# A change to a kernel

A Trainium2 kernel in raw Bass. Each change is traced through the code before it is run; then its result is given, and at the end why.

## The inputs

From the reference program:

~~~python
kernel_name = 'mk_sandwich_d1_jaxref_r2_a587f1'
~~~

The reference program's inputs, by name, type and shape:

~~~text
L0_attn_x: float32 [2, 8192, 512]
L0_attn_W_alpha_w: float32 [512, 512]
L0_attn_W_alpha_b: float32 [512]
L0_attn_W_B_w: float32 [512, 512]
L0_attn_W_B_b: float32 [512]
L0_attn_W_C_w: float32 [512, 512]
L0_attn_W_C_b: float32 [512]
L0_attn_D_param: float32 [512]
L0_attn_ln_w: float32 [512]
L0_attn_ln_b: float32 [512]
L0_ffn_weight: float32 [512, 512]
~~~

## The kernel

This version passes the check below. Parts that the changes do not touch are left out, as marked.

~~~python
from contextlib import ExitStack
import numpy as np
import concourse.bass as bass
from concourse import mybir
ALU = mybir.AluOpType
ACT = mybir.ActivationFunctionType
F32 = mybir.dt.float32
F16 = mybir.dt.float16
AX_X = mybir.AxisListType.X
RMAX = bass.bass_isa.ReduceOp.max
P = 128
EPS = 1e-5
ROUND = 1.5 * 2.0 ** 23
TINY = 1e-30
W_TOP = 2.0 ** 14
N_SCALE = 2.0 ** 11
Z_SCALE = 2.0 ** 10
H_TOP = 2.0 ** 15
LAG_N = 1
LAG_T1 = 2
LAG_D = 4
LAG_AU = 5
LAG_SPLIT = 6
LAG_Y = 9
LAG_Z = 10
LAG_Q = 11
LAG_F = 12
ROUND_BEATS = 16
def gated_scan_ternary_block(nc, x, Wa, ba, WB, bB, WC, bC, D, lw, lb, FW, ident, signs, out):
    B, T, DM = x.shape
    C = DM // P
    G = 4
    TILES = B * T // P
    GT = G * P
    assert B == 2 and C == 4 and DM == 512 and T % (2 * GT) == 0 and C == G
    assert TILES % ROUND_BEATS == 0
    SQ = float(np.sqrt(DM))
    HAD = float(np.float32(1.0 / np.sqrt(DM)))
    XS, DXS, OS, SS = ROUND_BEATS, 8, 4, 16
    with ExitStack() as ctx:
        def sb(name, shape, dt=F32):
            return ctx.enter_context(nc.sbuf_tensor(name, shape, dt))
        def bank(name):
            return ctx.enter_context(nc.psum_tensor(name, [P, DM], F32))
        def sem(name):
            return ctx.enter_context(nc.semaphore(name))
        WaT = sb("WaT", [P, 2, C, DM], F16)
        WBT = sb("WBT", [P, 2, C, DM], F16)
        WCT = sb("WCT", [P, 2, C, DM], F16)
# ... lines 50 to 52 left out
        I128 = sb("I128", [P, P])
        I16 = sb("I16", [P, P], F16)
        ones = sb("ones", [P, P])
        Dbc = sb("Dbc", [P, DM])
# ... lines 57 to 99 left out
        Wa_raw, WB_raw = hf[:, 0, :, :], hf[:, 1, :, :]
        Wa_l, WB_l = xt[:, XS - 2 * C:XS - C, :], xt[:, XS - C:XS, :]
        WC_raw = sb("WC_raw", [P, C, DM])
        FW_raw = sb("FW_raw", [P, C, DM])
        WC_s = WB_l
        lwb = ob[:, 0, :]
        lbb = ob[:, 1, :]
        junk = ob[:, 3, :]
        cols = sb("cols", [P, 24, C])
# ... lines 109 to 112 left out
        TA, TB, AL, UU, YY, XH, FF, TS = [bank(n) for n in ("TA", "TB", "AL", "UU", "YY", "XH", "FF", "TS")]
        turns = (TS, FF)
        TQ = TS[:, 0:DM // 2].bitcast(F16)
        x_loaded = [sem(f"x_loaded{n}") for n in range(XS)]
        stored = [sem(f"stored{n}") for n in range(OS)]
        wa_loaded = [sem(f"wa_loaded{j}") for j in range(C)]
        wb_loaded = [sem(f"wb_loaded{j}") for j in range(C)]
        (row_loaded, d_loaded, wc_loaded, fw_loaded, memset_done,
         prep_v, wl_done, w_scaled, w_turned, w_hi, w_lo, squares_done, norms_done, top_done, wc_hi,
         bnx_done, aggx_done, tx_done, powx_done, nbx_done, r1_done, er_done, gr_done, n1_done,
         T1_done, hi1_done, lo1_done, AL_done, U_done, sig_done, uev_done, scan_done,
         hhi_done, hlo_done, dx_done, db_done, Y_done, yev_done, bny_done, aggy_done, ty_done, powfy_done,
         x1_done, bnz_done, cy_done, aggz_done, tz_done, powz_done, nbz_done, z_done,
         bf1_done, bf2_done, T2_done, hi2_done, lo2_done, XH_done, amax_done, step_done,
         recip_done, q_done, q16_done, T3_done, qT_done, F_done, fev_done, bnf_done, aggf_done, tf_done,
         nbf_done, fin_done, final_done) = [sem(n) for n in (
            "row_loaded", "d_loaded", "wc_loaded", "fw_loaded", "memset_done",
            "prep_v", "wl_done", "w_scaled", "w_turned", "w_hi", "w_lo", "squares_done", "norms_done", "top_done", "wc_hi",
            "bnx_done", "aggx_done", "tx_done", "powx_done", "nbx_done", "r1_done", "er_done", "gr_done", "n1_done",
            "T1_done", "hi1_done", "lo1_done", "AL_done", "U_done", "sig_done", "uev_done", "scan_done",
# ... lines 133 to 136 left out
            "nbf_done", "fin_done", "final_done")]
        def wait(eng, s, count):
            if not isinstance(count, int) or count > 0:
                eng.wait_ge(s, count)
        def live(k0, tile):
            return not isinstance(k0, int) or 0 <= k0 + tile < TILES
        def beats(eng, beat, before, last=LAG_F + 1):
            for s in range(ROUND_BEATS):
                if s in before:
                    before[s]()
                beat(0, s)
            with eng.Fori(ROUND_BEATS, TILES - ROUND_BEATS + 1, ROUND_BEATS) as k0:
                for s in range(ROUND_BEATS):
                    beat(k0, s)
            for s in range(last):
                beat(TILES, s)
        def rows(k0, n):
            half = n // (2 * G)
            return (n // G) % 2, k0 * (P // 2) + half * GT + (n % G) * P
        block = ctx.enter_context(nc.Block())
        ready = {}
        @block.vector
        def _(dve):
            count = [0]
            def step(ins):
                count[0] += 1
                ins.then_inc(prep_v, 1)
                dve.wait_ge(prep_v, count[0])
            def rows_of(first, loaded, W_raw, W_l, badd, b_in, b_out, rm, wi, sa, name):
                for j in range(C):
                    dve.wait_ge(loaded[j], 16)
                    step(nc.vector.scalar_tensor_tensor(out=junk, in0=W_raw[:, j, :], scalar=1.0, in1=lbb,
                                                        op0=ALU.mult, op1=ALU.mult, accum_out=badd[:, j:j + 1]))
                    dve.wait_ge(wl_done, first + j + 1)
                    nc.vector.tensor_reduce(rm[:, j:j + 1], W_l[:, j, :], AX_X, ALU.max, apply_absolute_value=True)
                step(nc.vector.tensor_tensor(b_out, badd, b_in, ALU.add))
                step(nc.vector.tensor_scalar(rm, rm, TINY, None, ALU.max))
                step(nc.vector.reciprocal(wi, rm))
                step(nc.vector.tensor_scalar(wi, wi, W_TOP, None, ALU.mult))
                ready[name] = count[0]
                step(nc.vector.tensor_scalar(sa, rm, 1.0 / W_TOP, 1.0 / N_SCALE, ALU.mult, ALU.mult))
            def low_parts(first, WT):
                for j in range(C):
                    dve.wait_ge(w_hi, first + j + 1)
                    nc.vector.tensor_tensor(WT[:, 1, :, j * P:(j + 1) * P],
                                            turns[j % 2][:, :].rearrange("p (c n) -> p c n", c=C),
                                            WT[:, 0, :, j * P:(j + 1) * P], ALU.subtract).then_inc(w_lo, 1)
            def state_scales():
                dve.wait_ge(wc_loaded, 2 * 16)
                step(nc.vector.tensor_scalar(ab, bBp, -1.0, None, ALU.mult))
                step(nc.vector.tensor_tensor(ab, ab, bBp, ALU.max))
                dve.wait_ge(norms_done, 1)
                step(nc.vector.tensor_tensor(nrm, nrm, rmB, ALU.mult))
                step(nc.vector.scalar_tensor_tensor(out=sig, in0=nrm, scalar=SQ * 1.001, in1=ab,
                                                    op0=ALU.mult, op1=ALU.add))
                step(nc.vector.tensor_scalar(sig, sig, T / H_TOP, TINY, ALU.mult, ALU.max))
                ready["sig"] = count[0]
                step(nc.vector.reciprocal(isig, sig))
                step(nc.vector.tensor_tensor(su, saB, isig, ALU.mult))
                step(nc.vector.tensor_tensor(bu, bBp, isig, ALU.mult))
                ready["su"] = count[0]
            def wc_scale():
                dve.wait_ge(w_hi, 3 * C)
                step(nc.vector.tensor_reduce(top, WC_s.rearrange("p c d -> p (c d)"), AX_X, ALU.max,
                                             apply_absolute_value=True))
                ready["top"] = count[0]
                dve.wait_ge(top_done, 1)
                step(nc.vector.tensor_scalar(gtop, gtop, TINY, None, ALU.max))
                step(nc.vector.reciprocal(ginv, gtop))
                step(nc.vector.tensor_scalar(ginv, ginv, W_TOP, None, ALU.mult))
                step(nc.vector.tensor_scalar(Gp, gtop, 1.0 / W_TOP, None, ALU.mult))
                ready["ginv"] = count[0]
            def wc_low():
                dve.wait_ge(wc_hi, 1)
                step(nc.vector.scalar_tensor_tensor(out=WCT[:, 1, :, :].rearrange("p c d -> p (c d)"),
                                                    in0=WC_s.rearrange("p c d -> p (c d)"), scalar=ginv,
                                                    in1=WCT[:, 0, :, :].rearrange("p c d -> p (c d)"),
                                                    op0=ALU.mult, op1=ALU.subtract))
                ready["WC"] = count[0]
            def tern_scales():
                dve.wait_ge(fw_loaded, 2 * 16)
                step(nc.vector.tensor_reduce(asum, FW_raw[:, :, :], AX_X, ALU.add, apply_absolute_value=True))
                step(nc.vector.tensor_scalar(sc, asum, 1.0 / DM, 1e-5, ALU.mult, ALU.max))
                step(nc.vector.tensor_scalar(hp, sc, 0.5, None, ALU.mult))
                step(nc.vector.tensor_scalar(hn, sc, -0.5, None, ALU.mult))
                step(nc.vector.tensor_scalar(swc, sc, HAD / Z_SCALE, None, ALU.mult))
            def tern(j):
                step(nc.vector.tensor_scalar(junk, FW_raw[:, j, :], hn[:, j:j + 1], None, ALU.is_lt))
                step(nc.vector.scalar_tensor_tensor(out=FW_raw[:, j, :], in0=FW_raw[:, j, :], scalar=hp[:, j:j + 1],
                                                    in1=junk, op0=ALU.is_gt, op1=ALU.subtract))
                ready["tern", j] = count[0]
            def diagonal():
                for j in range(C):
                    step(nc.vector.tensor_scalar(swbc[:, j * P:(j + 1) * P], I128[:, :], swc[:, j:j + 1],
                                                 None, ALU.mult))
                ready["diag"] = count[0]
            def tern_first():
                tern_scales()
                tern(0)
                tern(1)
            def tern_rest():
                tern(2)
                tern(3)
                diagonal()
            dve.wait_ge(row_loaded, 5 * 16)
            rows_of(0, wa_loaded, Wa_raw, Wa_l, baw, ba_c, bap, rmA, wiA, saA, "A")
            rows_of(C, wb_loaded, WB_raw, WB_l, bBw, bB_c, bBp, rmB, wiB, saB, "B")
            before = {2: lambda: low_parts(0, WaT), 3: lambda: low_parts(C, WBT), 4: state_scales,
                      6: wc_scale, 8: wc_low, 9: tern_first, 10: tern_rest}
            def beat(k0, s):
                y, z, p, f, a = s - LAG_Y, s - LAG_Z, s - LAG_Q, s - LAG_F, s - LAG_SPLIT
                m, d = s - LAG_N, s - LAG_D
                sx, sm, sy, sz, sp_, sf = s % SS, m % SS, y % SS, z % SS, p % SS, f % SS
                sfy = s % SS
                if live(k0, a):
                    par, j = (a // G) % 2, a % G
                    wait(dve, uev_done, k0 + a + 1)
                    wait(dve, sig_done, k0 + a + 1)
# ... lines 255 to 261 left out
                    nc.vector.tensor_tensor_scan(hf[:, par, j, :], al[:, a % 2, :], UU[:, :], start,
                                                 ALU.mult, ALU.add).then_inc(scan_done, 1)
                if live(k0, z):
                    wait(dve, powz_done, k0 + z + 1)
# ... lines 266 to 293 left out
                if live(k0, m):
                    wait(dve, aggx_done, k0 + m + 1)
                    nc.vector.tensor_scalar(ve_x[:, sm, 0:1], mv_x[:, sm, 1:2], 1.0 + EPS, EPS * EPS,
                                            ALU.mult, ALU.add)
                    nc.vector.tensor_scalar(ve_x[:, sm, 1:2], mv_x[:, sm, 1:2], EPS, None,
                                            ALU.add).then_inc(tx_done, 1)
                if live(k0, f):
                    wait(dve, fev_done, k0 + f + 1)
                    nc.vector.bn_stats(st_f[:, sf, :], fb[:, f % 2, :]).then_inc(bnf_done, 1)
                if live(k0, f):
                    wait(dve, bnf_done, k0 + f + 1)
                if live(k0, y):
# ... lines 306 to 309 left out
                    nc.vector.scalar_tensor_tensor(out=yb[:, y % 2, :], in0=YY[:, :], scalar=gr[:, sy, :],
                                                   in1=dx[:, y % DXS, :], op0=ALU.mult,
                                                   op1=ALU.add).then_inc(yev_done, 1)
                if live(k0, f):
                    nc.vector.bn_aggr(mv_f[:, sf, :], st_f[:, sf, :]).then_inc(aggf_done, 1)
# ... lines 315 to 336 left out
                if live(k0, y):
                    wait(dve, aggy_done, k0 + y + 1)
                    nc.vector.tensor_tensor(ve_fy[:, sfy, 1:2], mv_y[:, sy, 1:2], er[:, sy, :],
                                            ALU.add).then_inc(ty_done, 1)
                if live(k0, d):
                    wait(dve, dx_done, k0 + d + 1)
                    wait(dve, r1_done, k0 + d + 1)
                    nc.vector.scalar_tensor_tensor(out=dx[:, d % DXS, :], in0=bCb[:, :], scalar=r1[:, d % SS, :],
                                                   in1=dx[:, d % DXS, :], op0=ALU.mult,
                                                   op1=ALU.add).then_inc(db_done, 1)
                if live(k0, f):
                    wait(dve, powfy_done, k0 + y + 1)
                    nc.vector.scalar_tensor_tensor(out=nb_f[:, sf, :], in0=mv_f[:, sf, 0:1], scalar=rs_fy[:, sfy, 0:1],
                                                   in1=cy[:, sf, :], op0=ALU.mult, op1=ALU.subtract,
                                                   reverse1=True).then_inc(nbf_done, 1)
                if live(k0, s):
                    wait(dve, x_loaded[s % XS], k0 + 16)
                    nc.vector.bn_stats(st_x[:, sx, :], xt[:, s % XS, :]).then_inc(bnx_done, 1)
                if live(k0, z):
                    wait(dve, hi2_done, k0 + z + 1)
# ... lines 357 to 359 left out
                if live(k0, y):
                    wait(dve, powfy_done, k0 + y + 1)
                    nc.vector.scalar_tensor_tensor(out=xt[:, y % XS, :], in0=yb[:, y % 2, :], scalar=rs_fy[:, sfy, 1:2],
                                                   in1=xt[:, y % XS, :], op0=ALU.mult,
                                                   op1=ALU.add).then_inc(x1_done, 1)
                    wait(dve, x1_done, k0 + y + 1)
                    nc.vector.bn_stats(st_z[:, sy, :], xt[:, y % XS, :]).then_inc(bnz_done, 1)
                if live(k0, s):
                    wait(dve, bnx_done, k0 + s + 1)
# ... lines 369 to 375 left out
                if live(k0, y):
                    wait(dve, aggz_done, k0 + y + 1)
                    nc.vector.tensor_scalar(ve_z[:, sy, :], mv_z[:, sy, 1:2], EPS, None, ALU.add).then_inc(tz_done, 1)
            beats(dve, beat, before)
        @block.tensor
        def _(pe):
            def turn(n):
                j = n % C
                if n < 2 * C:
                    pe.wait_ge(w_scaled, n + 1)
                elif n < 3 * C:
                    pe.wait_ge(wc_loaded, 2 * 16)
                else:
                    pe.wait_ge(prep_v, ready["tern", j])
                if n >= 2:
                    pe.wait_ge(w_lo if n - 2 < 2 * C else w_hi, n - 1)
                for c in range(C):
                    if n < 2 * C:
                        src = (Wa_l, WB_l)[n // C][:, j, c * P:(c + 1) * P]
                    elif n < 3 * C:
                        src = WC_raw[:, c, j * P:(j + 1) * P]
                    else:
                        src = FW_raw[:, j, c * P:(c + 1) * P]
                    last = nc.tensor.transpose(turns[n % 2][:, c * P:(c + 1) * P], src, I128[:, :])
                last.then_inc(w_turned, 1)
            def row_turn():
                pe.wait_ge(prep_v, ready["diag"])
                pe.wait_ge(w_hi, 4 * C - 1)
                for j in range(C):
                    last = nc.tensor.matmul(TS[:, j * P:(j + 1) * P], ones[:, :], swbc[:, j * P:(j + 1) * P],
                                            start=True, stop=True)
                last.then_inc(w_turned, 1)
            def turns_of(a, b):
                for n in range(a, b):
                    turn(n)
            def last_turns():
                turns_of(3 * C + 2, 4 * C)
                row_turn()
            pe.wait_ge(row_loaded, 5 * 16)
            pe.wait_ge(memset_done, 4)
            turns_of(0, C)
            before = {3: lambda: turns_of(C, 2 * C), 4: lambda: turns_of(2 * C, 2 * C + 2),
                      5: lambda: turns_of(2 * C + 2, 3 * C), 9: lambda: pe.wait_ge(prep_v, ready["WC"]),
                      10: lambda: turns_of(3 * C, 3 * C + 2), 11: last_turns}
            def project(bk, WT, a, i_par, done):
                for p, (wh, nh) in enumerate(((0, 0), (1, 0), (0, 1))):
                    for c in range(C):
                        last = nc.tensor.matmul(bk[:, :], WT[:, wh, c, (a % G) * P:(a % G + 1) * P],
                                                nT[:, i_par, nh, c, :], start=p == 0 and c == 0,
                                                stop=p == 2 and c == C - 1)
                last.then_inc(done, 1)
            def beat(k0, s):
                n = s - LAG_T1
                if live(k0, n):
                    wait(pe, n1_done, k0 + n + 1)
                    wait(pe, lo1_done, k0 + n)
                    for c in range(C):
                        last = nc.tensor.transpose(TA[:, c * P:(c + 1) * P], n1[:, n % 2, c * P:(c + 1) * P], I128[:, :])
                    last.then_inc(T1_done, 1)
                n = s - LAG_F
                if live(k0, n):
                    wait(pe, qT_done, k0 + n + 1)
                    wait(pe, fev_done, k0 + n)
                    for c in range(C):
                        last = nc.tensor.matmul(FF[:, :], qT[:, n % 2, c * P:(c + 1) * P], ternT[:, c, :],
                                                start=c == 0, stop=c == C - 1)
                    last.then_inc(F_done, 1)
                n = s - LAG_Y
                if live(k0, n):
                    par, i = (n // G) % 2, n % G
                    wait(pe, yev_done, k0 + n)
                    for c in range(C):
                        if i == 0:
                            wait(pe, hlo_done, k0 + n + c + 1)
                        for hh, wh in ((0, 0), (0, 1), (1, 0)):
                            last = nc.tensor.matmul(YY[:, :], hT[:, par, hh, c, i * P:(i + 1) * P], WCT[:, wh, c, :],
                                                    start=c == 0 and hh == wh == 0, stop=c == C - 1 and hh == 1)
                    last.then_inc(Y_done, 1)
                a = s - LAG_AU
                if live(k0, a):
                    if a % G == 0:
                        wait(pe, lo1_done, k0 + a + G)
                    wait(pe, sig_done, k0 + a)
                    project(AL, WaT, a, (a // G) % 2, AL_done)
                n = s - LAG_Q
                if live(k0, n):
                    if isinstance(k0, int) and k0 + n == 0:
                        pe.wait_ge(w_hi, 4 * C + 2)
                    wait(pe, q16_done, k0 + n + 1)
                    wait(pe, qT_done, k0 + n)
                    for c in range(C):
                        last = nc.tensor.transpose(TQ[:, c * P:(c + 1) * P], q16[:, n % 2, c * P:(c + 1) * P], I16[:, :])
                    last.then_inc(T3_done, 1)
                n = s - LAG_Z
                if live(k0, n):
                    wait(pe, bf2_done, k0 + n + 1)
                    wait(pe, lo2_done, k0 + n)
                    for c in range(C):
                        last = nc.tensor.transpose(TB[:, c * P:(c + 1) * P], w2[:, n % 2, c * P:(c + 1) * P], I128[:, :])
                    last.then_inc(T2_done, 1)
                if live(k0, a):
                    wait(pe, scan_done, k0 + a)
                    project(UU, WBT, a, (a // G) % 2, U_done)
                if live(k0, n):
                    wait(pe, lo2_done, k0 + n + 1)
                    wait(pe, q_done, k0 + n)
                    for c in range(C):
                        for hl in range(2):
                            last = nc.tensor.matmul(XH[:, c * P:(c + 1) * P], zT[:, n % 2, hl, c * P:(c + 1) * P],
                                                    S128[:, :], start=hl == 0, stop=hl == 1)
                    last.then_inc(XH_done, 1)
            beats(pe, beat, before)
        @block.scalar
        def _(act):
            def scale_rows(name, W_l, wi):
                act.wait_ge(prep_v, ready[name])
                for j in range(C):
                    nc.scalar.activation(W_l[:, j, :], W_l[:, j, :], ACT.Copy,
                                         scale=wi[:, j:j + 1]).then_inc(w_scaled, 1)
            def squares():
                act.wait_ge(w_scaled, 2 * C)
                for j in range(C):
                    if j:
                        act.wait_ge(squares_done, j)
                    nc.scalar.activation(YY[:, :], WB_l[:, j, :], ACT.Square, scale=1.0 / W_TOP,
                                         accum_out=ssq[:, j:j + 1]).then_inc(squares_done, 1)
            def high_parts(first, WT):
                for j in range(C):
                    act.wait_ge(w_turned, first + j + 1)
                    nc.scalar.activation(WT[:, 0, :, j * P:(j + 1) * P],
                                         turns[j % 2][:, :].rearrange("p (c n) -> p c n", c=C),
                                         ACT.Copy).then_inc(w_hi, 1)
            def state_scaled(a, b):
                act.wait_ge(prep_v, ready["sig"])
                for j in range(a, b):
                    act.wait_ge(w_turned, 2 * C + j + 1)
                    nc.scalar.activation(WC_s[:, j, :], turns[j % 2][:, :], ACT.Copy,
                                         scale=sig[:, j:j + 1]).then_inc(w_hi, 1)
            def wc_high():
                act.wait_ge(prep_v, ready["ginv"])
                nc.scalar.activation(WCT[:, 0, :, :].rearrange("p c d -> p (c d)"),
                                     WC_s.rearrange("p c d -> p (c d)"), ACT.Copy, scale=ginv).then_inc(wc_hi, 1)
            def tern_out(a, b):
                for j in range(a, b):
                    act.wait_ge(w_turned, 3 * C + j + 1)
                    nc.scalar.activation(ternT[:, :, j * P:(j + 1) * P],
                                         turns[j % 2][:, :].rearrange("p (c n) -> p c n", c=C),
                                         ACT.Copy).then_inc(w_hi, 1)
            def last_out():
                tern_out(2, C)
                act.wait_ge(w_turned, 4 * C + 1)
                nc.scalar.activation(swbc[:, :], TS[:, :], ACT.Copy).then_inc(w_hi, 1)
                nc.scalar.activation(I16[:, :], I128[:, :], ACT.Copy).then_inc(w_hi, 1)
            def third():
                high_parts(C, WBT)
                squares()
            act.preload_act_table(ACT.Sigmoid)
            scale_rows("A", Wa_l, wiA)
            high_parts(0, WaT)
            scale_rows("B", WB_l, wiB)
            before = {3: third, 4: lambda: state_scaled(0, 2), 5: lambda: state_scaled(2, C),
                      6: lambda: act.wait_ge(prep_v, ready["su"]), 7: wc_high,
                      10: lambda: tern_out(0, 2), 11: last_out}
            def beat(k0, s):
                a = s - LAG_SPLIT
                if live(k0, a):
                    j = a % G
                    wait(act, U_done, k0 + a + 1)
                    nc.scalar.activation(UU[:, :], UU[:, :], ACT.Identity, bias=bu[:, j:j + 1],
                                         scale=su[:, j:j + 1]).then_inc(uev_done, 1)
                n = s - LAG_T1
                if live(k0, n):
# ... lines 548 to 550 left out
                        wait(act, U_done, k0 + n - G)
                    nc.scalar.activation(nT[:, par, 0, :, i * P:(i + 1) * P], TA[:, :].rearrange("p (c t) -> p c t", c=C),
                                         ACT.Copy, scale=N_SCALE).then_inc(hi1_done, 1)
                if live(k0, a):
                    par, j = (a // G) % 2, a % G
                    wait(act, scan_done, k0 + a + 1)
                    if j == 0:
# ... lines 558 to 609 left out
                    wait(act, dx_done, k0 + n - 1)
                    nc.scalar.activation(n1[:, n % 2, :], xt[:, n % XS, :], ACT.Identity, bias=nb_x[:, q, :],
                                         scale=rs_x[:, q, 0:1]).then_inc(n1_done, 1)
            beats(act, beat, before)
        @block.gpsimd
        def _(pool):
            pool.memset(pw[:, 0:1], -0.5).then_inc(memset_done, 1)
            pool.memset(pw[:, 1:2], 0.5).then_inc(memset_done, 1)
            pool.memset(ones[:, :], 1.0).then_inc(memset_done, 1)
            pool.memset(ve_fy[:, :, :], 1.0).then_inc(memset_done, 1)
            pool.wait_ge(memset_done, 4)
            pool.wait_ge(row_loaded, 5 * 16)
            for first, loaded, W_raw, W_l in ((0, wa_loaded, Wa_raw, Wa_l), (C, wb_loaded, WB_raw, WB_l)):
                for j in range(C):
                    pool.wait_ge(loaded[j], 16)
                    nc.gpsimd.tensor_tensor(W_l[:, j, :], W_raw[:, j, :], lwb, ALU.mult).then_inc(wl_done, 1)
            def norms():
                pool.wait_ge(squares_done, C)
                nc.gpsimd.tensor_tensor(nrm, ssq, pw[:, 1:2].broadcast_to([P, C]), ALU.pow).then_inc(norms_done, 1)
            def common_top():
                pool.wait_ge(prep_v, ready["top"])
                pool.partition_all_reduce(gtop, top, P, RMAX).then_inc(top_done, 1)
            before = {2: lambda: pool.wait_ge(d_loaded, 16), 4: norms, 6: common_top, 12: lambda: pool.wait_ge(w_hi, 4 * C + 2)}
            def halves(ap, stage):
                if stage == 1:
                    return ap[:, 0:DM // 2], ap[:, DM // 2:DM]
                v = ap.rearrange("p (g h b) -> p g h b", g=2, h=2)
                return v[:, :, 0, :], v[:, :, 1, :]
            def beat(k0, s):
                y, z, f, a = s - LAG_Y, s - LAG_Z, s - LAG_F, s - LAG_SPLIT
                if live(k0, a):
                    par, j = (a // G) % 2, a % G
                    wait(pool, hhi_done, k0 + a + 1)
                    nc.gpsimd.tensor_tensor(hT[:, par, 1, j, :], hf[:, par, j, :], hT[:, par, 0, j, :],
                                            ALU.subtract).then_inc(hlo_done, 1)
                if live(k0, z):
                    wait(pool, z_done, k0 + z + 1)
                    wait(pool, bf2_done, k0 + z)
                    (a0, a1), (o0, o1) = halves(zb[:, z % 2, :], 1), halves(w1[:, :], 1)
                    nc.gpsimd.tensor_tensor(o0, a0, a1, ALU.add)
                    nc.gpsimd.tensor_tensor(o1, a0, a1, ALU.subtract).then_inc(bf1_done, 1)
                n = s - LAG_N
                if live(k0, n):
                    q = n % SS
                    wait(pool, tx_done, k0 + n + 1)
                    nc.gpsimd.tensor_tensor(rs_x[:, q, :], ve_x[:, q, :], pw[:, 0:2], ALU.pow).then_inc(powx_done, 1)
                if live(k0, z):
                    wait(pool, bf1_done, k0 + z + 1)
                    wait(pool, T2_done, k0 + z - 1)
                    (a0, a1), (o0, o1) = halves(w1[:, :], 2), halves(w2[:, z % 2, :], 2)
                    nc.gpsimd.tensor_tensor(o0, a0, a1, ALU.add)
                    nc.gpsimd.tensor_tensor(o1, a0, a1, ALU.subtract).then_inc(bf2_done, 1)
                if live(k0, y) or live(k0, f):
                    if live(k0, f):
                        wait(pool, tf_done, k0 + f + 1)
                    if live(k0, y):
                        wait(pool, ty_done, k0 + y + 1)
                    nc.gpsimd.tensor_tensor(rs_fy[:, s % SS, :], ve_fy[:, s % SS, :], pw[:, 0:1].broadcast_to([P, 2]),
                                            ALU.pow).then_inc(powfy_done, 1)
                n = s - LAG_T1
                if live(k0, n):
                    wait(pool, n1_done, k0 + n + 1)
                    wait(pool, yev_done, k0 + n - DXS + 1)
                    nc.gpsimd.tensor_tensor(dx[:, n % DXS, :], n1[:, n % 2, :], Dbc[:, :], ALU.mult).then_inc(dx_done, 1)
                if live(k0, f):
                    wait(pool, fin_done, k0 + f + 1)
                    nc.gpsimd.tensor_tensor(ob[:, f % OS, :], ob[:, f % OS, :], xt[:, f % XS, :],
                                            ALU.add).then_inc(final_done, 1)
                if live(k0, y):
                    q = y % SS
                    wait(pool, tz_done, k0 + y + 1)
                    nc.gpsimd.tensor_tensor(rs_z[:, q, :], ve_z[:, q, :], pw[:, 0:1], ALU.pow).then_inc(powz_done, 1)
            beats(pool, beat, before)
        @block.sync
        def _(sp):
            def load(k0, n):
                b, t0 = rows(k0, n)
                wait(sp, final_done, k0 + n - XS + 1)
                sp.dma_start(xt[:, n % XS, :], x[b, bass.ds(t0, P), :]).then_inc(x_loaded[n % XS], 16)
            def row(v):
                return v.rearrange("(a d) -> a d", a=1).broadcast_to([P, DM])
            sp.dma_start(lwb, row(lw)).then_inc(row_loaded, 16)
            sp.dma_start(lbb, row(lb)).then_inc(row_loaded, 16)
            for j in range(C):
                sp.dma_start(Wa_raw[:, j, :], Wa[j * P:(j + 1) * P, :]).then_inc(wa_loaded[j], 16)
            sp.dma_start(ba_c, ba.rearrange("(j p) -> p j", p=P), allow_slow_non_contiguous=True).then_inc(row_loaded, 16)
            sp.dma_start(bB_c, bB.rearrange("(j p) -> p j", p=P), allow_slow_non_contiguous=True).then_inc(row_loaded, 16)
            sp.dma_start(I128[:, :], ident[:, :]).then_inc(row_loaded, 16)
            for j in range(C):
                sp.dma_start(WB_raw[:, j, :], WB[j * P:(j + 1) * P, :]).then_inc(wb_loaded[j], 16)
            sp.dma_start(Dbc[:, :], row(D)).then_inc(d_loaded, 16)
            for n in range(C):
                load(0, n)
            sp.dma_start(WC_raw[:, :, :], WC.rearrange("(j p) d -> p j d", p=P)).then_inc(wc_loaded, 16)
            sp.dma_start(bCb[:, :], row(bC)).then_inc(wc_loaded, 16)
            for n in range(C, 2 * C):
                load(0, n)
            sp.dma_start(FW_raw[:, :, :], FW.rearrange("(j p) d -> p j d", p=P)).then_inc(fw_loaded, 16)
            sp.dma_start(S128[:, :], signs[:, :]).then_inc(fw_loaded, 16)
            def beat(k0, s):
                n = s - XS
                if live(k0, n):
                    b, t0 = rows(k0, n)
                    wait(sp, final_done, k0 + n + 1)
                    sp.dma_start(out[b, bass.ds(t0, P), :], ob[:, n % OS, :]).then_inc(stored[n % OS], 16)
                if live(k0, s) and not (isinstance(k0, int) and k0 + s < 2 * C):
                    if isinstance(k0, int) and k0 + s == XS - 2 * C:
                        sp.wait_ge(w_turned, C)
                    if isinstance(k0, int) and k0 + s == XS - C:
                        sp.wait_ge(prep_v, ready["WC"])
                    load(k0, s)
            beats(sp, beat, {}, XS)
            for n in range(OS):
                sp.wait_ge(stored[n], 16 * TILES // OS)
_INS = ["L0_attn_x", "L0_attn_W_alpha_w", "L0_attn_W_alpha_b", "L0_attn_W_B_w", "L0_attn_W_B_b", "L0_attn_W_C_w",
        "L0_attn_W_C_b", "L0_attn_D_param", "L0_attn_ln_w", "L0_attn_ln_b", "L0_ffn_weight"]
def kernel(**inputs):
# ... lines 727 to 735 left out
    for name, a in given:
        arrays[f"in_{name}_dram"] = a
        args.append(nc.dram_tensor(f"in_{name}_dram", a.shape, mybir.dt.from_np(a.dtype), kind="ExternalInput").ap())
    x = given[0][1]
    args.append(nc.dram_tensor("out_0_dram", x.shape, mybir.dt.float32, kind="ExternalOutput").ap())
# ... lines 741 to 744 left out
~~~

## The check

Each version is built for the chip and then run in the instruction-level simulator with its race detector on. The run must end, and the outputs must be finite and agree with the reference within bounds. A version can fail by a data race, a semaphore race, a deadlock, NaN or inf, wrong values, a read of memory that it has not written, or a refusal by the build. The simulator fills memory that was never written with NaN and refuses most reads of bytes that still belong to an earlier tile.

## Change 1, to the kernel above

~~~diff
--- before.py
+++ after.py
@@ -117,7 +117,7 @@
         stored = [sem(f"stored{n}") for n in range(OS)]
         wa_loaded = [sem(f"wa_loaded{j}") for j in range(C)]
         wb_loaded = [sem(f"wb_loaded{j}") for j in range(C)]
-        (row_loaded, d_loaded, wc_loaded, fw_loaded, memset_done,
+        (lw_loaded, ident_loaded, row_loaded, d_loaded, wc_loaded, fw_loaded, memset_done,
          prep_v, wl_done, w_scaled, w_turned, w_hi, w_lo, squares_done, norms_done, top_done, wc_hi,
          bnx_done, aggx_done, tx_done, powx_done, nbx_done, r1_done, er_done, gr_done, n1_done,
          T1_done, hi1_done, lo1_done, AL_done, U_done, sig_done, uev_done, scan_done,
@@ -126,7 +126,7 @@
          bf1_done, bf2_done, T2_done, hi2_done, lo2_done, XH_done, amax_done, step_done,
          recip_done, q_done, q16_done, T3_done, qT_done, F_done, fev_done, bnf_done, aggf_done, tf_done,
          nbf_done, fin_done, final_done) = [sem(n) for n in (
-            "row_loaded", "d_loaded", "wc_loaded", "fw_loaded", "memset_done",
+            "lw_loaded", "ident_loaded", "row_loaded", "d_loaded", "wc_loaded", "fw_loaded", "memset_done",
             "prep_v", "wl_done", "w_scaled", "w_turned", "w_hi", "w_lo", "squares_done", "norms_done", "top_done", "wc_hi",
             "bnx_done", "aggx_done", "tx_done", "powx_done", "nbx_done", "r1_done", "er_done", "gr_done", "n1_done",
             "T1_done", "hi1_done", "lo1_done", "AL_done", "U_done", "sig_done", "uev_done", "scan_done",
@@ -140,10 +140,12 @@
                 eng.wait_ge(s, count)
         def live(k0, tile):
             return not isinstance(k0, int) or 0 <= k0 + tile < TILES
-        def beats(eng, beat, before, last=LAG_F + 1):
+        def steps_at(steps, k0, s):
+            if isinstance(k0, int) and k0 == 0 and s in steps:
+                for part in steps[s]:
+                    part()
+        def beats(eng, beat, last=LAG_F + 1):
             for s in range(ROUND_BEATS):
-                if s in before:
-                    before[s]()
                 beat(0, s)
             with eng.Fori(ROUND_BEATS, TILES - ROUND_BEATS + 1, ROUND_BEATS) as k0:
                 for s in range(ROUND_BEATS):
@@ -162,19 +164,27 @@
                 count[0] += 1
                 ins.then_inc(prep_v, 1)
                 dve.wait_ge(prep_v, count[0])
-            def rows_of(first, loaded, W_raw, W_l, badd, b_in, b_out, rm, wi, sa, name):
-                for j in range(C):
-                    dve.wait_ge(loaded[j], 16)
-                    step(nc.vector.scalar_tensor_tensor(out=junk, in0=W_raw[:, j, :], scalar=1.0, in1=lbb,
-                                                        op0=ALU.mult, op1=ALU.mult, accum_out=badd[:, j:j + 1]))
-                    dve.wait_ge(wl_done, first + j + 1)
+            def top_of_rows(first, loaded, W_raw, W_l, rm, blocks):
+                for j in blocks:
+                    if j % 2:
+                        dve.wait_ge(loaded[j], 16)
+                        step(nc.vector.tensor_tensor(W_l[:, j, :], W_raw[:, j, :], lwb, ALU.mult))
+                    else:
+                        dve.wait_ge(wl_done, (first + j) // 2 + 1)
                     nc.vector.tensor_reduce(rm[:, j:j + 1], W_l[:, j, :], AX_X, ALU.max, apply_absolute_value=True)
-                step(nc.vector.tensor_tensor(b_out, badd, b_in, ALU.add))
+            def row_scales(rm, wi, sa, name):
                 step(nc.vector.tensor_scalar(rm, rm, TINY, None, ALU.max))
                 step(nc.vector.reciprocal(wi, rm))
                 step(nc.vector.tensor_scalar(wi, wi, W_TOP, None, ALU.mult))
                 ready[name] = count[0]
                 step(nc.vector.tensor_scalar(sa, rm, 1.0 / W_TOP, 1.0 / N_SCALE, ALU.mult, ALU.mult))
+            def whole_bias(W_raw, badd, b_in, b_out, name):
+                dve.wait_ge(row_loaded, 3 * 16)
+                for j in range(C):
+                    step(nc.vector.scalar_tensor_tensor(out=junk, in0=W_raw[:, j, :], scalar=1.0, in1=lbb,
+                                                        op0=ALU.mult, op1=ALU.mult, accum_out=badd[:, j:j + 1]))
+                step(nc.vector.tensor_tensor(b_out, badd, b_in, ALU.add))
+                ready[name] = count[0]
             def low_parts(first, WT):
                 for j in range(C):
                     dve.wait_ge(w_hi, first + j + 1)
@@ -182,7 +192,6 @@
                                             turns[j % 2][:, :].rearrange("p (c n) -> p c n", c=C),
                                             WT[:, 0, :, j * P:(j + 1) * P], ALU.subtract).then_inc(w_lo, 1)
             def state_scales():
-                dve.wait_ge(wc_loaded, 2 * 16)
                 step(nc.vector.tensor_scalar(ab, bBp, -1.0, None, ALU.mult))
                 step(nc.vector.tensor_tensor(ab, ab, bBp, ALU.max))
                 dve.wait_ge(norms_done, 1)
@@ -230,24 +239,28 @@
                     step(nc.vector.tensor_scalar(swbc[:, j * P:(j + 1) * P], I128[:, :], swc[:, j:j + 1],
                                                  None, ALU.mult))
                 ready["diag"] = count[0]
-            def tern_first():
-                tern_scales()
-                tern(0)
-                tern(1)
-            def tern_rest():
-                tern(2)
-                tern(3)
-                diagonal()
-            dve.wait_ge(row_loaded, 5 * 16)
-            rows_of(0, wa_loaded, Wa_raw, Wa_l, baw, ba_c, bap, rmA, wiA, saA, "A")
-            rows_of(C, wb_loaded, WB_raw, WB_l, bBw, bB_c, bBp, rmB, wiB, saB, "B")
-            before = {2: lambda: low_parts(0, WaT), 3: lambda: low_parts(C, WBT), 4: state_scales,
-                      6: wc_scale, 8: wc_low, 9: tern_first, 10: tern_rest}
+            def top_A(*blocks):
+                top_of_rows(0, wa_loaded, Wa_raw, Wa_l, rmA, blocks)
+            def top_B(*blocks):
+                top_of_rows(C, wb_loaded, WB_raw, WB_l, rmB, blocks)
+            front = {2: [lambda: dve.wait_ge(lw_loaded, 16), lambda: top_A(1, 0, 3, 2), lambda: row_scales(rmA, wiA, saA, "A")],
+                     3: [lambda: top_B(1, 0)],
+                     4: [lambda: top_B(3, 2), lambda: row_scales(rmB, wiB, saB, "B")],
+                     6: [state_scales]}
+            during = {2: [lambda: whole_bias(Wa_raw, baw, ba_c, bap, "ba")],
+                      3: [lambda: low_parts(0, WaT)],
+                      4: [lambda: whole_bias(WB_raw, bBw, bB_c, bBp, "bB")],
+                      5: [lambda: low_parts(C, WBT)],
+                      6: [tern_scales, lambda: tern(0)],
+                      7: [wc_scale], 8: [wc_low],
+                      9: [lambda: tern(1), diagonal],
+                      10: [lambda: tern(2), lambda: tern(3)]}
             def beat(k0, s):
                 y, z, p, f, a = s - LAG_Y, s - LAG_Z, s - LAG_Q, s - LAG_F, s - LAG_SPLIT
                 m, d = s - LAG_N, s - LAG_D
                 sx, sm, sy, sz, sp_, sf = s % SS, m % SS, y % SS, z % SS, p % SS, f % SS
                 sfy = s % SS
+                steps_at(front, k0, s)
                 if live(k0, a):
                     par, j = (a // G) % 2, a % G
                     wait(dve, uev_done, k0 + a + 1)
@@ -297,6 +310,7 @@
                                             ALU.mult, ALU.add)
                     nc.vector.tensor_scalar(ve_x[:, sm, 1:2], mv_x[:, sm, 1:2], EPS, None,
                                             ALU.add).then_inc(tx_done, 1)
+                steps_at(during, k0, s)
                 if live(k0, f):
                     wait(dve, fev_done, k0 + f + 1)
                     nc.vector.bn_stats(st_f[:, sf, :], fb[:, f % 2, :]).then_inc(bnf_done, 1)
@@ -339,6 +353,8 @@
                     nc.vector.tensor_tensor(ve_fy[:, sfy, 1:2], mv_y[:, sy, 1:2], er[:, sy, :],
                                             ALU.add).then_inc(ty_done, 1)
                 if live(k0, d):
+                    if isinstance(k0, int) and k0 + d == 0:
+                        dve.wait_ge(wc_loaded, 2 * 16)
                     wait(dve, dx_done, k0 + d + 1)
                     wait(dve, r1_done, k0 + d + 1)
                     nc.vector.scalar_tensor_tensor(out=dx[:, d % DXS, :], in0=bCb[:, :], scalar=r1[:, d % SS, :],
@@ -376,7 +392,7 @@
                 if live(k0, y):
                     wait(dve, aggz_done, k0 + y + 1)
                     nc.vector.tensor_scalar(ve_z[:, sy, :], mv_z[:, sy, 1:2], EPS, None, ALU.add).then_inc(tz_done, 1)
-            beats(dve, beat, before)
+            beats(dve, beat)
         @block.tensor
         def _(pe):
             def turn(n):
@@ -411,12 +427,12 @@
             def last_turns():
                 turns_of(3 * C + 2, 4 * C)
                 row_turn()
-            pe.wait_ge(row_loaded, 5 * 16)
+            pe.wait_ge(ident_loaded, 16)
             pe.wait_ge(memset_done, 4)
-            turns_of(0, C)
-            before = {3: lambda: turns_of(C, 2 * C), 4: lambda: turns_of(2 * C, 2 * C + 2),
-                      5: lambda: turns_of(2 * C + 2, 3 * C), 9: lambda: pe.wait_ge(prep_v, ready["WC"]),
-                      10: lambda: turns_of(3 * C, 3 * C + 2), 11: last_turns}
+            after_T1 = {3: [lambda: turns_of(0, C)], 4: [lambda: turns_of(C, C + 2)], 5: [lambda: turns_of(C + 2, 2 * C)],
+                        6: [lambda: turns_of(2 * C, 2 * C + 2)], 7: [lambda: turns_of(2 * C + 2, 3 * C)],
+                        9: [lambda: pe.wait_ge(prep_v, ready["WC"])],
+                        10: [lambda: turns_of(3 * C, 3 * C + 2)], 11: [last_turns]}
             def project(bk, WT, a, i_par, done):
                 for p, (wh, nh) in enumerate(((0, 0), (1, 0), (0, 1))):
                     for c in range(C):
@@ -432,6 +448,7 @@
                     for c in range(C):
                         last = nc.tensor.transpose(TA[:, c * P:(c + 1) * P], n1[:, n % 2, c * P:(c + 1) * P], I128[:, :])
                     last.then_inc(T1_done, 1)
+                steps_at(after_T1, k0, s)
                 n = s - LAG_F
                 if live(k0, n):
                     wait(pe, qT_done, k0 + n + 1)
@@ -484,7 +501,7 @@
                             last = nc.tensor.matmul(XH[:, c * P:(c + 1) * P], zT[:, n % 2, hl, c * P:(c + 1) * P],
                                                     S128[:, :], start=hl == 0, stop=hl == 1)
                     last.then_inc(XH_done, 1)
-            beats(pe, beat, before)
+            beats(pe, beat)
         @block.scalar
         def _(act):
             def scale_rows(name, W_l, wi):
@@ -526,17 +543,15 @@
                 act.wait_ge(w_turned, 4 * C + 1)
                 nc.scalar.activation(swbc[:, :], TS[:, :], ACT.Copy).then_inc(w_hi, 1)
                 nc.scalar.activation(I16[:, :], I128[:, :], ACT.Copy).then_inc(w_hi, 1)
-            def third():
-                high_parts(C, WBT)
-                squares()
             act.preload_act_table(ACT.Sigmoid)
-            scale_rows("A", Wa_l, wiA)
-            high_parts(0, WaT)
-            scale_rows("B", WB_l, wiB)
-            before = {3: third, 4: lambda: state_scaled(0, 2), 5: lambda: state_scaled(2, C),
-                      6: lambda: act.wait_ge(prep_v, ready["su"]), 7: wc_high,
-                      10: lambda: tern_out(0, 2), 11: last_out}
+            after_hi1 = {2: [lambda: scale_rows("A", Wa_l, wiA)], 3: [lambda: high_parts(0, WaT)],
+                         4: [lambda: scale_rows("B", WB_l, wiB)],
+                         5: [lambda: high_parts(C, WBT), squares, lambda: act.wait_ge(prep_v, ready["ba"])],
+                         6: [lambda: state_scaled(0, 2)], 7: [lambda: state_scaled(2, C)], 8: [wc_high],
+                         10: [lambda: tern_out(0, 2)], 11: [last_out]}
+            front = {6: [lambda: act.wait_ge(prep_v, ready["su"])]}
             def beat(k0, s):
+                steps_at(front, k0, s)
                 a = s - LAG_SPLIT
                 if live(k0, a):
                     j = a % G
@@ -551,6 +566,7 @@
                         wait(act, U_done, k0 + n - G)
                     nc.scalar.activation(nT[:, par, 0, :, i * P:(i + 1) * P], TA[:, :].rearrange("p (c t) -> p c t", c=C),
                                          ACT.Copy, scale=N_SCALE).then_inc(hi1_done, 1)
+                steps_at(after_hi1, k0, s)
                 if live(k0, a):
                     par, j = (a // G) % 2, a % G
                     wait(act, scan_done, k0 + a + 1)
@@ -610,7 +626,7 @@
                     wait(act, dx_done, k0 + n - 1)
                     nc.scalar.activation(n1[:, n % 2, :], xt[:, n % XS, :], ACT.Identity, bias=nb_x[:, q, :],
                                          scale=rs_x[:, q, 0:1]).then_inc(n1_done, 1)
-            beats(act, beat, before)
+            beats(act, beat)
         @block.gpsimd
         def _(pool):
             pool.memset(pw[:, 0:1], -0.5).then_inc(memset_done, 1)
@@ -618,9 +634,8 @@
             pool.memset(ones[:, :], 1.0).then_inc(memset_done, 1)
             pool.memset(ve_fy[:, :, :], 1.0).then_inc(memset_done, 1)
             pool.wait_ge(memset_done, 4)
-            pool.wait_ge(row_loaded, 5 * 16)
-            for first, loaded, W_raw, W_l in ((0, wa_loaded, Wa_raw, Wa_l), (C, wb_loaded, WB_raw, WB_l)):
-                for j in range(C):
+            def products(loaded, W_raw, W_l):
+                for j in range(0, C, 2):
                     pool.wait_ge(loaded[j], 16)
                     nc.gpsimd.tensor_tensor(W_l[:, j, :], W_raw[:, j, :], lwb, ALU.mult).then_inc(wl_done, 1)
             def norms():
@@ -629,7 +644,9 @@
             def common_top():
                 pool.wait_ge(prep_v, ready["top"])
                 pool.partition_all_reduce(gtop, top, P, RMAX).then_inc(top_done, 1)
-            before = {2: lambda: pool.wait_ge(d_loaded, 16), 4: norms, 6: common_top, 12: lambda: pool.wait_ge(w_hi, 4 * C + 2)}
+            front = {2: [lambda: pool.wait_ge(lw_loaded, 16), lambda: products(wa_loaded, Wa_raw, Wa_l), lambda: pool.wait_ge(d_loaded, 16)],
+                     3: [lambda: products(wb_loaded, WB_raw, WB_l)],
+                     6: [norms], 8: [common_top], 12: [lambda: pool.wait_ge(w_hi, 4 * C + 2)]}
             def halves(ap, stage):
                 if stage == 1:
                     return ap[:, 0:DM // 2], ap[:, DM // 2:DM]
@@ -637,6 +654,7 @@
                 return v[:, :, 0, :], v[:, :, 1, :]
             def beat(k0, s):
                 y, z, f, a = s - LAG_Y, s - LAG_Z, s - LAG_F, s - LAG_SPLIT
+                steps_at(front, k0, s)
                 if live(k0, a):
                     par, j = (a // G) % 2, a % G
                     wait(pool, hhi_done, k0 + a + 1)
@@ -679,7 +697,7 @@
                     q = y % SS
                     wait(pool, tz_done, k0 + y + 1)
                     nc.gpsimd.tensor_tensor(rs_z[:, q, :], ve_z[:, q, :], pw[:, 0:1], ALU.pow).then_inc(powz_done, 1)
-            beats(pool, beat, before)
+            beats(pool, beat)
         @block.sync
         def _(sp):
             def load(k0, n):
@@ -688,23 +706,28 @@
                 sp.dma_start(xt[:, n % XS, :], x[b, bass.ds(t0, P), :]).then_inc(x_loaded[n % XS], 16)
             def row(v):
                 return v.rearrange("(a d) -> a d", a=1).broadcast_to([P, DM])
-            sp.dma_start(lwb, row(lw)).then_inc(row_loaded, 16)
+            load(0, 0)
+            sp.dma_start(lwb, row(lw)).then_inc(lw_loaded, 16)
+            for j in range(2):
+                sp.dma_start(Wa_raw[:, j, :], Wa[j * P:(j + 1) * P, :]).then_inc(wa_loaded[j], 16)
+            sp.dma_start(I128[:, :], ident[:, :]).then_inc(ident_loaded, 16)
+            load(0, 1)
+            for j in range(2, C):
+                sp.dma_start(Wa_raw[:, j, :], Wa[j * P:(j + 1) * P, :]).then_inc(wa_loaded[j], 16)
+            sp.dma_start(Dbc[:, :], row(D)).then_inc(d_loaded, 16)
             sp.dma_start(lbb, row(lb)).then_inc(row_loaded, 16)
-            for j in range(C):
-                sp.dma_start(Wa_raw[:, j, :], Wa[j * P:(j + 1) * P, :]).then_inc(wa_loaded[j], 16)
             sp.dma_start(ba_c, ba.rearrange("(j p) -> p j", p=P), allow_slow_non_contiguous=True).then_inc(row_loaded, 16)
             sp.dma_start(bB_c, bB.rearrange("(j p) -> p j", p=P), allow_slow_non_contiguous=True).then_inc(row_loaded, 16)
-            sp.dma_start(I128[:, :], ident[:, :]).then_inc(row_loaded, 16)
+            load(0, 2)
             for j in range(C):
                 sp.dma_start(WB_raw[:, j, :], WB[j * P:(j + 1) * P, :]).then_inc(wb_loaded[j], 16)
-            sp.dma_start(Dbc[:, :], row(D)).then_inc(d_loaded, 16)
-            for n in range(C):
+            for n in range(3, C + 2):
                 load(0, n)
             sp.dma_start(WC_raw[:, :, :], WC.rearrange("(j p) d -> p j d", p=P)).then_inc(wc_loaded, 16)
             sp.dma_start(bCb[:, :], row(bC)).then_inc(wc_loaded, 16)
-            for n in range(C, 2 * C):
+            sp.dma_start(FW_raw[:, :, :], FW.rearrange("(j p) d -> p j d", p=P)).then_inc(fw_loaded, 16)
+            for n in range(C + 2, 2 * C):
                 load(0, n)
-            sp.dma_start(FW_raw[:, :, :], FW.rearrange("(j p) d -> p j d", p=P)).then_inc(fw_loaded, 16)
             sp.dma_start(S128[:, :], signs[:, :]).then_inc(fw_loaded, 16)
             def beat(k0, s):
                 n = s - XS
@@ -718,7 +741,7 @@
                     if isinstance(k0, int) and k0 + s == XS - C:
                         sp.wait_ge(prep_v, ready["WC"])
                     load(k0, s)
-            beats(sp, beat, {}, XS)
+            beats(sp, beat, XS)
             for n in range(OS):
                 sp.wait_ge(stored[n], 16 * TILES // OS)
 _INS = ["L0_attn_x", "L0_attn_W_alpha_w", "L0_attn_W_alpha_b", "L0_attn_W_B_w", "L0_attn_W_B_b", "L0_attn_W_C_w",
~~~

### Trace

1. The hunks in order:
- Semaphores `lw_loaded` and `ident_loaded` are added to both tuples.
- `steps_at` replaces `before` in `beats`.
- `rows_of` splits into `top_of_rows`, `row_scales` and `whole_bias` (W_l, rm, wi, sa, badd, junk, lwb, lbb).
- `state_scales` loses its `wc_loaded` wait, which moves to the `d` section.
- DVE lists `front` and `during` are formed, and hooks placed in its beat.
- PE: `ident_loaded` wait, list `after_T1`.
- ACT: lists `after_hi1` and `front`.
- Pool: `products` handles even blocks only; its `front` list.
- SP: DMA order and semaphores change; `beats` calls lose an argument.

2. Semaphore names. Both tuples gain the two names in the same first positions, so the pairing holds. `row_loaded` now receives lbb, ba_c and bB_c: 3 * 16 = 48. The one remaining wait is `dve.wait_ge(row_loaded, 3 * 16)`, the full total. lwb raises `lw_loaded` to 16 and I128 raises `ident_loaded` to 16, each from one DMA. Closed.

3. `steps_at`. Prologue beats have k0 = 0, the Fori beats a non-int k0, and the tail k0 = TILES. Each list therefore runs once per beat of the prologue. `beats(sp, beat, XS)` binds XS to `last`. `ready` is filled while the vector block is traced, ahead of the others, and "ba", "su", "sig", "ginv", "diag" and "tern" are all set there. Closed.

4. Product counts. Pool handles j = 0, 2 of A (wl_done 1, 2), then of B (3, 4). DVE waits `(first + j) // 2 + 1`: A gives 1 and 2; B gives (4+0)//2+1 = 3 and (4+2)//2+1 = 4. Odd blocks: DVE waits `loaded[j]` and does the product inside `step`. lwb: DVE and pool both wait `lw_loaded` at beat 2 first. In `whole_bias`, even W_raw blocks are covered because DVE saw wl_done, and pool waited on `loaded[j]` before that product. Closed.

5. Row maxima: does `row_scales` read finished values? Run A with blocks 1, 0, 3, 2:
- j=1: `step(...)` on W_l[1], then `nc.vector.tensor_reduce(rm[:, j:j + 1], ...)` writes rm[1], with no increment.
- j=0: wait wl_done ≥ 1, reduce writes rm[0].
- j=3: wait, `step` product; its increment and wait come behind both earlier reduces.
- then reduce writes rm[3].
- j=2: wait wl_done ≥ 2, reduce writes rm[2].
- next lambda: `step(nc.vector.tensor_scalar(rm, rm, TINY, None, ALU.max))` reads and writes all of rm.

What stands between the last reduce and that tensor_scalar? The `dve.wait_ge(prep_v, count[0])` inside `step` comes after its instruction, not before it. The last wait before it, wl_done ≥ 2, is a pool increment and precedes the rm[2] reduce. So nothing waits for the completion of the reduces of rm[3] and rm[2].

6. Was there a separator earlier? In `rows_of` the last reduce was followed by `step(nc.vector.tensor_tensor(b_out, badd, b_in, ALU.add))`, which touches no rm, increments prep_v and is waited on. That instruction was both an intervening Vector op and a wait. It now lives in `whole_bias`, in the `during` list of a later place in the beat. The block's removal took the wait with it.

7. Does Vector program order alone make the read safe? The Trainium skill's VectorE page says it does not: a same-engine read-after-write with no semaphore between consecutive DVE ops was measured stale, specifically for a [P,1] `tensor_reduce` statistic used as the next op's scalar operand. Here rm is a tensor operand of [P, C], but the page's statement covers a `tensor_copy` of a just-written tail too. The kernel itself puts waits at such places, as in `wait(dve, x1_done, k0 + y + 1)` before `bn_stats`, and in `tern_scales`, where the reduce is inside `step`. The suspicion stands: rm[2] and rm[3] are read, and overwritten, with no ordering. B repeats it: `top_B(3, 2)` followed at once by `row_scales(rmB, ...)` in beat 4.

8. Aliases. Wa_raw is hf[:, 0]; the first scan into it is a = 0, beat 6; its readers are all in beat 2 on DVE and pool, the pool ones seen by wl_done. WB_raw is hf[:, 1], written from a = 4, beat 10; its last reader is in beat 4. lwb, lbb and junk are ob slots 0, 1, 3; the first output tile is f = 0 at beat 12, f = 3 at beat 15, and `tern(3)` uses junk at beat 10. W_l holds xt slots 8 to 15, reloaded from s = 8 after `w_turned` ≥ 4 and s = 12 after "WC". Closed.

9. Deadlock, beats 2 to 5. ACT beat 2 scales A after "A"; PE beat 3 turns 0 to 3 and turn 2 needs w_lo 1, from DVE beat 3 `low_parts`, which needs w_hi 1 from ACT beat 3. ACT's hi1 there needs tile 1's T1, issued before the turns. Turns 6 and 7 in beat 5 need w_lo 5 and 6, from DVE beat 5. `project(UU, WBT, 0, ...)` in beat 5 reads only block 0 of WBT, covered by w_lo ≥ 6. No cycle on the printed lines.

10. Deadlock, beats 6 to 11. DVE front 6 needs norms_done: pool front 6 after ACT beat 5 squares. `wc_scale` in DVE beat 7 needs top_done from pool front 8. Pool beat 7 needs tx_done 7, which DVE issues before `during`; hhi from ACT beat 7; and n1 tile 5 from ACT beat 6. So pool reaches beat 8. ACT `wc_high` in beat 8 follows "ginv", and `wc_low` in DVE beat 8 follows it. Turn 10 needs w_hi 9 from ACT beat 6. No cycle seen; parts of `beat` are left out and are not judged.

11. Other new reads. DVE's `diagonal` reads I128 without its own ident wait, but DVE has waited w_hi, reached through PE transposes that waited `ident_loaded`. bCb: the moved `wc_loaded` wait stands before its first read at d = 0. Operands are SBUF for Pool. Closed.

12. Weighing: the one fault found is in step 5, certain in the instruction order on every run, first met in beat 2 on rmA and again on rmB in beat 4. The values may well come out right in a simulator that runs in order, but the race detector has two unordered accesses to rm on the Vector engine. Forecast: a data race.

Verdict before the run: it fails with a data race (chance of passing: 6 in 100).

### Result

The version failed with a data race.

~~~text
RaceCondition: Single-core race (core 0)
READ(cols) without proper synchronization with prior op WRITE(cols) which is DVE instruction #14, but this READ is only synchronized with DVE instructions through #13.
Prior Instruction I-78 : DVE TensorReduce wait:S[prep_v]>=2 out=[dt.float32@cols_set+27:[[96, 128], [1, 1]]] in=[dt.float32@xt_set+5632:[[8192, 128], [1, 512]]] op=AluOpType.max axis=AxisListType.X apply_absolute_value=True 
Current Instruction I-81 : DVE TensorScalarPtr out=[dt.float32@cols_set+24:[[96, 128], [1, 4]]] in=[dt.float32@cols_set+24:[[96, 128], [1, 4]], 0.000000000000000000000000000001] op0=AluOpType.max reverse0=False op1=AluOpType.bypass reverse1=False apply_transpose=False is_tensor_scalar_addr=False is_scalar_tensor_tensor=False is_tensor_tensor_scan=False negate_second_output=False  update:S[prep_v]++1
~~~

## Trying a fix

Step 5 found this: I-78 is the `TensorReduce` for j=3, DVE instruction #14, writing cols+27, and I-81 is the TINY `tensor_scalar` reading cols+24 to cols+27 while synchronized only through #13. The later j=2 reduce and the B rows repeat the gap.

~~~diff
--- before.py
+++ after.py
@@ -172,5 +172,5 @@
                     else:
                         dve.wait_ge(wl_done, (first + j) // 2 + 1)
-                    nc.vector.tensor_reduce(rm[:, j:j + 1], W_l[:, j, :], AX_X, ALU.max, apply_absolute_value=True)
+                    step(nc.vector.tensor_reduce(rm[:, j:j + 1], W_l[:, j, :], AX_X, ALU.max, apply_absolute_value=True))
             def row_scales(rm, wi, sa, name):
                 step(nc.vector.tensor_scalar(rm, rm, TINY, None, ALU.max))
~~~

Each row reduce now increments `prep_v` and is waited on, so both `row_scales` calls read finished columns. The eight extra counts enter `count[0]` before every recorded `ready` value, so all waits shift together. No cross-engine wait is added and no cycle appears. The remaining risk is a second race or a deadlock in the reordered front, hidden by this early stop, especially beside the left-out lines. Chance of passing: 83 in 100.

The patched version passed the check.

The pass confirms that an increment and a wait behind each reduce of `top_of_rows` close the race and that no second fault shows; the patched version was not run on a chip. It cures the fault. One increment and wait behind the last reduce before each `row_scales` would do, so the patch waits more often than the fault requires. "before every recorded `ready` value" is false: only four of the eight counts precede "A" and "ba".

## Why change 1 failed

The rule that decides the case, from the message and from the VectorE page of the Trainium skill, is that a Vector read of an earlier Vector result needs a wait that covers it or an explicit drain. Before the change the wait inside `step` behind the `b_out` addition covered every earlier reduce.

On a chip the rm[2] reduce is the Vector instruction directly before the read, the situation the VectorE page of the Trainium skill measured as stale (for a scalar operand and for a tile's tail). A stale column would give a wrong scale; this kernel's case is not run.

The trace in hindsight. The forecast was right, and by the real cause. Steps 5 and 6 decided it and hold. Step 9's "No cycle on the printed lines" and step 10's "No cycle seen" rested partly on left-out parts of `beat`; the patched version, which differs only in the `step` around the reduce, supports them as far as the simulator goes. Its pass also supports the aliases and moved waits of steps 8 and 11 there.

To carry over. When a block is moved out of a Vector sequence, list the waits inside it, and check that each Vector result written before it still has, ahead of its first Vector reader, a wait on an increment that its own instruction or a later compute instruction of its engine carries, or on another engine's increment that is itself ordered after the result, or an explicit drain. The wait on `wl_done` does not cover the reduces here, because the Pool products wait for no reduce of their own matrix.
